# A change to a kernel

A Trainium2 kernel in raw Bass. Each change is traced through the code before it is run; then its result is given, and at the end why.

## The inputs

From the reference program:

~~~python
kernel_name = 'mk_adj_seq_d1_adj_512_18ca49'
_drawn_inputs = setup_inputs
def setup_inputs(seed: int = 0):
    np.random.seed(seed)
    _w = jnp.asarray
    def _rec_inputs():
        import jax
        import jax.numpy as jnp
        _gk = jax.random.key(seed)
        x = -0.0005207 + 1.001 * jax.random.normal(jax.random.fold_in(_gk, 1), (8192, 512), jnp.float32)
        _a = jax.random.bernoulli(jax.random.fold_in(_gk, 2), 0.00195312, (8192, 8192))
        adj = _a.astype(jnp.int32)
        return x, adj
    x, adj = _rec_inputs()
    def _L0_gnn_setup():
        import jax, jax.numpy as jnp
        import numpy as np
        N, DIM = (4096, 512)
        F_OUT = DIM // 8
        HID = int(DIM * 2.0)
        ALPHA = 0.2
        MASK_VAL = -9000000000000000.0
        def _layernorm(x, g, b, eps=1e-05):
            mu = x.mean(-1, keepdims=True)
            var = ((x - mu) ** 2).mean(-1, keepdims=True)
            return (x - mu) * jax.lax.rsqrt(var + eps) * g + b
        key = jax.random.key(seed)
        ks = jax.random.split(key, 8)
        x = jax.random.normal(ks[0], (N, DIM), jnp.float32)
        adj = jax.random.randint(ks[1], (N, N), 0, 2, jnp.int32)
        W = jax.random.normal(ks[2], (DIM, F_OUT), jnp.float32) * 0.1
        a = jax.random.normal(ks[3], (2 * F_OUT, 1), jnp.float32) * 0.1
        fc_w = jax.random.normal(ks[4], (DIM, F_OUT), jnp.float32) * 0.1
        fc_b = jnp.zeros((DIM,), jnp.float32)
        ln1_g = jnp.ones((DIM,), jnp.float32)
        ln1_b = jnp.zeros((DIM,), jnp.float32)
        ln2_g = jnp.ones((DIM,), jnp.float32)
        ln2_b = jnp.zeros((DIM,), jnp.float32)
        fc1_w = jax.random.normal(ks[5], (HID, DIM), jnp.float32) * 0.05
        fc1_b = jnp.zeros((HID,), jnp.float32)
        fc2_w = jax.random.normal(ks[6], (DIM, HID), jnp.float32) * 0.05
        fc2_b = jnp.zeros((DIM,), jnp.float32)
        return dict(x=x, adj=adj, W=W, a=a, fc_w=fc_w, fc_b=fc_b, ln1_g=ln1_g, ln1_b=ln1_b, ln2_g=ln2_g, ln2_b=ln2_b, fc1_w=fc1_w, fc1_b=fc1_b, fc2_w=fc2_w, fc2_b=fc2_b)
    _L0_gnn_all = _L0_gnn_setup()
    _L0_gnn_in = {k: v for k, v in _L0_gnn_all.items() if k in ('W', 'a', 'fc_w', 'fc_b', 'ln1_g', 'ln1_b', 'ln2_g', 'ln2_b', 'fc1_w', 'fc1_b', 'fc2_w', 'fc2_b', )}
    del _L0_gnn_all
    return {
        "x": x,
        "adj": adj,
        "L0_gnn_W": _L0_gnn_in["W"],
        "L0_gnn_a": _L0_gnn_in["a"],
        "L0_gnn_fc_w": _L0_gnn_in["fc_w"],
        "L0_gnn_fc_b": _L0_gnn_in["fc_b"],
        "L0_gnn_ln1_g": _L0_gnn_in["ln1_g"],
        "L0_gnn_ln1_b": _L0_gnn_in["ln1_b"],
        "L0_gnn_ln2_g": _L0_gnn_in["ln2_g"],
        "L0_gnn_ln2_b": _L0_gnn_in["ln2_b"],
        "L0_gnn_fc1_w": _L0_gnn_in["fc1_w"],
        "L0_gnn_fc1_b": _L0_gnn_in["fc1_b"],
        "L0_gnn_fc2_w": _L0_gnn_in["fc2_w"],
        "L0_gnn_fc2_b": _L0_gnn_in["fc2_b"],
    }
def setup_inputs(seed=0):
    import zlib
    import numpy as np
    out = dict(_drawn_inputs(seed))
    spreads = {'L0_gnn_fc_b': (0.0, 0.1),
     'L0_gnn_ln1_g': (1.0, 0.2),
     'L0_gnn_ln1_b': (0.0, 0.1),
     'L0_gnn_ln2_g': (1.0, 0.2),
     'L0_gnn_ln2_b': (0.0, 0.1),
     'L0_gnn_fc1_b': (0.0, 0.1),
     'L0_gnn_fc2_b': (0.0, 0.1)}
    factors = {}
    for name, (base, spread) in spreads.items():
        noise = np.random.default_rng([zlib.crc32(name.encode()), seed]).standard_normal(out[name].shape)
        drawn = base * np.exp(spread * noise) if base else spread * noise
        out[name] = jnp.asarray(drawn.astype(out[name].dtype))
    for name, factor in factors.items():
        out[name] = (out[name] * factor).astype(out[name].dtype)
    return out
~~~

## The kernel

This version passes the check below. Parts that the changes do not touch are left out, as marked.

~~~python
from contextlib import ExitStack
import concourse.bass as bass
from concourse import mybir
F32 = mybir.dt.float32
F32R = mybir.dt.float32r
BF16 = mybir.dt.bfloat16
I32 = mybir.dt.int32
I8 = mybir.dt.int8
U8 = mybir.dt.uint8
U32 = mybir.dt.uint32
FP8 = mybir.dt.float8e4
ALU = mybir.AluOpType
ACT = mybir.ActivationFunctionType
AX_X = mybir.AxisListType.X
RMAX = bass.bass_isa.ReduceOp.max
P = 128
Q = 32
SLOPE = 0.2
EPS = 1e-5
HEADROOM = 48.0
EDGE_BYTE = 0x40
EDGE_WORD = 0x40404040
class Steps:
    def __init__(self, eng, sem, before):
        self.eng, self.sem, self.n = eng, sem, before
    def did(self, ins):
        ins.then_inc(self.sem, 1)
        self.n = self.n + 1
    def wait(self):
        self.eng.wait_ge(self.sem, self.n)
def in_register(eng, value):
    return value if isinstance(value, int) else eng.snap(value)
def gat_layer(nc, x, adj, W, a, fc_wT, fc_b, ln1_g, ln1_b, ln2_g, ln2_b, fc1_wT, fc1_b, fc2_wT, fc2_b, out):
    N, D = x.shape
    F = W.shape[1]
    HID = fc1_wT.shape[1]
    KC = D // P
    HC = HID // P
    C1 = F + 1
    PART = 3 * C1
    NB = N // 512
    SUB = 4
    NBL = 16
    STG = 4
    QC = N // 4
    NT = N // P
    RING = 2
    BYTES = 2
    CR = 4
    def w_chunks(j):
        return range(j, j + 1) if j < 12 else range(2 * j - 12, min(2 * j - 10, 16))
    def act_chunks(n, b):
        return range(3 if isinstance(n, int) and n == 0 else 1 if b in (3, 4, 5) else 2, 4)
    EV = 14
    assert D == 512 and F == 64 and HID == 1024 and N == 8192
    s_dram = nc.dram_tensor("f_src_rows", [1, N], F32).ap()
    with ExitStack() as ctx:
        def sb(name, shape, dt):
            return ctx.enter_context(nc.sbuf_tensor(name, shape, dt))
        def sem(name):
            return ctx.enter_context(nc.semaphore(name))
        uv = sb("uv", [P, NT, 2 * PART], BF16)
        w1h = sb("w1h", [P, KC, HID], F32R)
        w1l = sb("w1l", [P, KC, HID], F32R)
        w2h = sb("w2h", [P, HC, D], F32R)
        w2l = sb("w2l", [P, HC, D], F32R)
# ... lines 67 to 72 left out
        xrows = sb("xrows", [P, SUB, D], F32)
        work = sb("work", [P, 2080], F32)
        xnext = sb("xnext", [P, 2, D], F32)
# ... lines 76 to 82 left out
        hT = sb("hT", [P, SUB * P], F32R)
        biases = sb("biases", [P, 2, D], F32)
        ident = sb("ident", [P, P], F32)
        ones = sb("ones", [P, P], F32)
# ... lines 87 to 93 left out
        b1c = sb("b1c", [P, HC], F32)
        lnc = sb("lnc", [P, 4, KC], F32)
        stat = sb("stat", [P, 4, 6], F32)
        mv = sb("mv", [P, 2, 4, 2], F32)
# ... lines 98 to 106 left out
        acc = ctx.enter_context(nc.psum_tensor("acc", [P, SUB, 512], F32))
        rowp = ctx.enter_context(nc.psum_tensor("rowp", [P, 2, 512], F32))
        turn = ctx.enter_context(nc.psum_tensor("turn", [P, 2, 512], F32))
        whs = edges[:, :, :].bitcast(F32).rearrange("p a b -> p (a b)").rearrange("p (t f) -> p t f", f=F)
        xin = [
            adj_ring[:, 0, :].bitcast(F32), adj_ring[:, 1, :].bitcast(F32),
            xrows[:, :, :].rearrange("p a b -> p (a b)"), work[:, 0:2048],
        ]
        xT = signs[:, :, :].bitcast(F32)
# ... lines 116 to 135 left out
        const_landed = sem("const_landed")
        late_landed = sem("late_landed")
        const_made = sem("const_made")
        prep_step = sem("prep_step")
# ... lines 140 to 163 left out
        fc_high = sem("fc_high")
        x_biased = sem("x_biased")
        out_biased = sem("out_biased")
        piece_landed = [sem(f"piece_landed{i}") for i in range(RING)]
        bytes_ready = sem("bytes_ready")
# ... lines 169 to 178 left out
        fc_done = sem("fc_done")
        x1_done = sem("x1_done")
        bn_done = sem("bn_done")
        aggr_done = sem("aggr_done")
        xhat2_ready = sem("xhat2_ready")
        var2_step = sem("var2_step")
        rstd2_ready = sem("rstd2_ready")
        h2_turned = sem("h2_turned")
        h2h_ready = sem("h2h_ready")
        h2l_ready = sem("h2l_ready")
        fc1_done = sem("fc1_done")
        gelu_done = sem("gelu_done")
        m_ready = sem("m_ready")
        fc2_done = sem("fc2_done")
        out_added = sem("out_added")
        stored = [sem(f"stored{i}") for i in range(2)]
        x_landed = sem("x_landed")
        w_landed = [sem(f"w_landed{i}") for i in range(4)]
        w_scaled = sem("w_scaled")
        w_high = sem("w_high")
        w_low = sem("w_low")
        c1_done = sem("c1_done")
        c1_ready = sem("c1_ready")
        CONSTS = 16 * 6
        block = ctx.enter_context(nc.Block())
        @block.sync
        def _(sp):
            def load_xin(b, u, quarters=(0, 1)):
                for q in quarters:
                    sp.dma_start(xin[u][Q * q:Q * q + Q, :],
                                 x[bass.ds(QC * q + P * b, P), :].rearrange("(p k) d -> p (k d)", k=4))\
                      .then_inc(xin_landed[u], 16)
            load_xin(0, 0)
            sp.dma_start(wraw, W.rearrange("(c p) f -> p c f", p=P)).then_inc(const_landed, 16)
            sp.dma_start(a_bc, a.to_broadcast([P, 2 * F])).then_inc(const_landed, 16)
            for i, v in enumerate((ln1_g, ln1_b, ln2_g, ln2_b)):
                sp.dma_start(lnc[:, i, :], v).then_inc(const_landed, 16)
            for u in range(1, 4):
                load_xin(u, u)
            sp.dma_start(b1c[:], fc1_b).then_inc(late_landed, 16)
            for i, v in enumerate((fc_b, fc2_b)):
                sp.dma_start(biases[:, i, :], v.to_broadcast([P, D])).then_inc(late_landed, 16)
            for h in range(2):
                sp.dma_start(fcs[F * h:F * h + F, :], fc_wT).then_inc(late_landed, 16)
            with sp.Fori(1, 4) as i:
                for u in range(4):
                    used = in_register(sp, 16 * i + (4 * u - 12))
# ... lines 226 to 233 left out
            def load_srows(n):
                sp.dma_start(srows[:, n % 2, :], s_dram[0:1, bass.ds(n * 512, 512)].to_broadcast([P, 512]))\
                  .then_inc(srow_landed, 16)
            load_srows(0)
            def load_piece(n, i):
                for q in (0, 1):
                    col = QC * q + 512 * (i // SUB)
                    sp.dma_start(adj_ring[Q * q:Q * q + Q, i % RING, :].rearrange("r (g c) -> r g c", g=4),
                                 adj[bass.ds(n * 512 + (i % SUB) * P, P), col:col + 512]
                                 .rearrange("(g r) c -> r g c", r=Q)).then_inc(piece_landed[i % RING], 16)
            def load_w(j):
                src = fc1_wT[P * (j // 2):P * (j // 2) + P, 512 * (j % 2):512 * (j % 2) + 512] if j < 8 \
                    else fc2_wT[P * (j - 8):P * (j - 8) + P, :]
                sp.dma_start(xrows[:, j % 4, :], src).then_inc(w_landed[j % 4], 16)
            for i in range(8):
                if i >= RING:
# ... lines 250 to 254 left out
            def load_x(m, p):
                sp.dma_start(xnext[:, :, :],
                             x[bass.ds(m * 512 + p * 256, 256), :].rearrange("(t p) d -> p t d", p=P))\
                  .then_inc(x_landed, 16)
            def store(m, p):
                sp.dma_start(out[bass.ds(m * 512 + p * 256, 256), :].rearrange("(t p) d -> p t d", p=P),
                             xrows[:, 2 * p:2 * p + 2, :]).then_inc(stored[p], 16)
            def ahead(n, j, last=False):
                if not (last and j >= 8):
                    due = in_register(sp, 16 * n + (j + 9 - RING))
                    sp.wait_ge(bytes_ready, due)
                    load_piece(n + (j + 8) // 16, (j + 8) % 16)
                if j == 4 and not last:
                    made = in_register(sp, 32 * n + 2)
                    sp.wait_ge(mask_step, made)
                    load_srows(n + 1)
            for j in range(16):
                ahead(0, j)
                for c in w_chunks(j - 1) if j else ():
                    if c < 12:
                        sp.wait_ge(w_low, c + 1)
                        load_w(c + 4)
            load_x(0, 0)
            def iteration(n, first=False, last=False):
                for j in range(16):
                    ahead(n, j, last)
                    if j == 2 and not first:
                        due = in_register(sp, 2 * n - 3)
                        sp.wait_ge(out_added, due)
                        store(n - 2, 0)
                    if j == 6:
                        due = in_register(sp, 4 * n - 2)
                        sp.wait_ge(x1_done, due)
                        load_x(n - 1, 1)
                    if j == 10 and not first:
                        due = in_register(sp, 2 * n - 2)
                        sp.wait_ge(out_added, due)
                        store(n - 2, 1)
                    if j == 13:
                        due = in_register(sp, 4 * n)
                        sp.wait_ge(x1_done, due)
                        load_x(n, 0)
            iteration(1, first=True)
            with sp.Fori(2, NB - 1) as n:
                iteration(n)
            iteration(NB - 1, last=True)
            sp.wait_ge(out_added, 2 * NB - 3)
            store(NB - 2, 0)
            sp.wait_ge(x1_done, 4 * NB - 2)
            load_x(NB - 1, 1)
            for p in range(2):
                if p:
                    sp.wait_ge(out_added, 2 * NB - 1)
                    store(NB - 1, 0)
                sp.wait_ge(out_added, 2 * NB - 2 + 2 * p)
                store(NB - 2 + p, 1)
            for p in range(2):
                sp.wait_ge(stored[p], 16 * NB)
        @block.gpsimd
        def _(pool):
# ... lines 315 to 320 left out
                               pattern=[[-1, P]], channel_multiplier=1).then_inc(const_made, 1)
            def inverse_of(b, s, used):
                pool.wait_ge(stats_done, b + 1)
                if used:
                    pool.wait_ge(xhat_act, 2 * b - 2)
                pool.tensor_tensor(rstd[:, s, :], mv[:, s, :, 1], eps[:], ALU.add)
                pool.tensor_tensor(shift[:, s, :], mv[:, s, :, 0], minus[:], ALU.mult).then_inc(var_step, 1)
                pool.wait_ge(var_step, 2 * b + 1)
                pool.tensor_tensor(rstd[:, s, :], rstd[:, s, :], mhalf[:], ALU.pow).then_inc(var_step, 1)
                pool.wait_ge(var_step, 2 * b + 2)
                pool.tensor_tensor(shift[:, s, :], shift[:, s, :], rstd[:, s, :], ALU.mult).then_inc(rstd_ready, 1)
            for b in range(2):
                inverse_of(b, b, False)
            with pool.Fori(1, NBL // 2) as i:
                for s in range(2):
                    inverse_of(2 * i + s, s, True)
            pool.wait_ge(table_step, 1)
            pool.partition_all_reduce(dmax[:, 1:2], dmax[:, 0:1], P, RMAX).then_inc(dmax_ready, 1)
            def scale_w(j):
                pool.wait_ge(c1_done, j + 1)
                pool.tensor_tensor(xrows[:, j % 4, :], xrows[:, j % 4, :],
                                   lnc[:, 2, j // 2:j // 2 + 1].to_broadcast([P, D]), ALU.mult).then_inc(w_scaled, 1)
            scale_w(0)
            for j in range(16):
                if j < 7:
                    scale_w(j + 1)
                pool.wait_ge(w_high, j + 1)
                hi, lo = (w1h, w1l) if j < 8 else (w2h, w2l)
                c, cols = (j // 2, slice(512 * (j % 2), 512 * (j % 2) + 512)) if j < 8 else (j - 8, slice(0, D))
                pool.tensor_tensor(lo[:, c, cols], xrows[:, j % 4, :], hi[:, c, cols].bitcast(F32), ALU.subtract)\
                    .then_inc(w_low, 1)
            def bias_x(m, p):
                pool.wait_ge(x_landed, 32 * m + (16 * p + 16))
                pool.tensor_tensor(xnext[:], xnext[:], biases[:, 0:1, :].to_broadcast([P, 2, D]), ALU.add)\
                    .then_inc(x_biased, 1)
            def layer_norm(m, p):
                for t in range(2):
                    h = 2 * p + t
                    pool.wait_ge(aggr_done, 4 * m + (h + 1))
                    pool.tensor_tensor(rstd2[:, t:t + 1], mv2[:, t, 1:2], eps[:, 0:1], ALU.add).then_inc(var2_step, 1)
                    pool.wait_ge(var2_step, 4 * m + (h + 1))
                    pool.tensor_tensor(rstd2[:, t:t + 1], rstd2[:, t:t + 1], mhalf[:, 0:1], ALU.pow)\
                        .then_inc(rstd2_ready, 1)
                pool.wait_ge(xhat2_ready, 4 * m + (2 * p + 2))
                xr = xrows[:, 2 * p:2 * p + 2, :]
                pool.tensor_tensor(xr, xr, biases[:, 1:2, :].to_broadcast([P, 2, D]), ALU.add).then_inc(out_biased, 1)
            pool.wait_ge(late_landed, 16 * 5)
            bias_x(0, 0)
            with pool.Fori(0, NB - 1) as m:
                layer_norm(m, 0)
                bias_x(m, 1)
                layer_norm(m, 1)
                bias_x(m + 1, 0)
            layer_norm(NB - 1, 0)
            bias_x(NB - 1, 1)
            layer_norm(NB - 1, 1)
        @block.scalar
        def _(act):
            def load_xin(b, u):
                for q in (2, 3):
                    act.dma_start(xin[u][Q * q:Q * q + Q, :],
                                  x[bass.ds(QC * q + P * b, P), :].rearrange("(p k) d -> p (k d)", k=4))\
                       .then_inc(xin_landed[u], 16)
            def load_piece(n, i):
                for q in (2, 3):
                    col = QC * q + 512 * (i // SUB)
                    act.dma_start(adj_ring[Q * q:Q * q + Q, i % RING, :].rearrange("r (g c) -> r g c", g=4),
                                  adj[bass.ds(n * 512 + (i % SUB) * P, P), col:col + 512]
                                  .rearrange("(g r) c -> r g c", r=Q)).then_inc(piece_landed[i % RING], 16)
            for u in range(4):
                load_xin(u, u)
            act.wait_ge(const_made, 1)
            act.activation(c1[:, 0:4], mhalf[:], ACT.Exp).then_inc(exp_table, 1)
            def move_xT(b, k):
                act.wait_ge(x_turned, 4 * b + (k + 1))
                act.activation(xT[:, k, :], turn[:, k % 2, :], ACT.Copy).then_inc(xT_ready, 1)
            def piece(b, u, first=False, more=True):
                act.wait_ge(rstd_ready, b + 1)
                for k in (2, 3):
                    xt = xin[u][:, D * k:D * k + D]
                    act.activation(xt, xt, ACT.Identity, scale=rstd[:, u % 2, k:k + 1], bias=shift[:, u % 2, k:k + 1])\
                       .then_inc(xhat_act, 1)
                if first:
                    act.wait_ge(prep_sums, 1)
                for k in range(4):
                    move_xT(b, k)
                if more:
                    load_xin(b + 4, u)
            for u in range(4):
                piece(u, u, first=(u == 0))
            with act.Fori(1, 3) as i:
                for u in range(4):
                    piece(4 * i + u, u)
# ... lines 414 to 418 left out
            act.activation(u_tab[:, :, 0], d_tab[:], ACT.Exp, bias=dmax[:, 2:3])
            act.activation(u_tab[:, :, 1], d_tab[:], ACT.Exp, scale=SLOPE, bias=dmax[:, 3:4]).then_inc(exps_done, 1)
            def parts(st):
                for t in range(2):
                    for v in range(2):
                        act.wait_ge(uv_rest, 6 * st + 2 * t + v + 1)
                        c = PART * v + C1 * t
                        act.activation(uv[:, 16 * st:16 * st + 16, c:c + C1], uf[v], ACT.Copy).then_inc(uv_part, 1)
            def load_next(n, i, last=False):
                if not (last and i + RING >= 16):
                    done = in_register(act, 16 * n + (i + 1))
                    act.wait_ge(bytes_ready, done)
                    load_piece(n + (i + RING) // 16, (i + RING) % 16)
            def to_bytes(n, i):
                slot, at = i % RING, i % BYTES
                act.wait_ge(piece_landed[slot], 64 * (8 * n + (i // RING + 1)))
                if not (isinstance(n, int) and n * 16 + i < BYTES):
                    act.wait_ge(turned, 16 * n + (i + 1 - BYTES))
                act.activation(byte_ring[:, at, :].bitcast(I8), adj_ring[:, slot, :], ACT.Sign, scale=-1.0, bias=0.5)\
                   .then_inc(bytes_ready, 1)
            def take_signs(n, b):
                if b == 0:
                    act.wait_ge(srow_landed, 16 * n + 16)
                if not (isinstance(n, int) and 16 * n + b < CR):
                    act.wait_ge(masks_used, 16 * n + (b + 1 - CR))
                    act.sem_inc(signs_begun, 1)
                for k in act_chunks(n, b):
                    last = act.activation(sbi[:, b % CR, :, k], srows[:, n % 2, :], ACT.Sign,
                                          bias=d_tab[:, 4 * b + k:4 * b + k + 1])
                last.then_inc(act_signs, 1)
# ... lines 449 to 452 left out
            parts(2)
            load_next(0, 0)
            load_next(0, 1)
            to_bytes(0, 2)
            to_bytes(0, 3)
            take_signs(0, 0)
            load_next(0, 2)
            load_next(0, 3)
            take_signs(0, 1)
            act.wait_ge(table_step, 8)
            act.activation(ab_tab[:], ab_tab[:], ACT.Exp).then_inc(exps_done, 1)
            take_signs(0, 2)
            act.activation(rstd[:, 0, :], mhalf[:], ACT.Gelu)
            to_bytes(0, 4)
            to_bytes(0, 5)
            parts(3)
            load_next(0, 4)
            def split_high(j):
                if j < 8:
                    act.wait_ge(w_scaled, j + 1)
                    high = w1h[:, j // 2, 512 * (j % 2):512 * (j % 2) + 512]
                else:
                    act.wait_ge(w_landed[j % 4], 16 * (j // 4 + 1))
                    high = w2h[:, j - 8, :]
                act.activation(high, xrows[:, j % 4, :], ACT.Copy).then_inc(w_high, 1)
            def move_hT(m, of=turn[:, 1, :]):
                act.wait_ge(h_turned, m + 1)
                act.activation(hT[:], of, ACT.Copy).then_inc(hT_ready, 1)
            def move_h2(m, p, t, of=turn[:, 1, :]):
                act.wait_ge(h2_turned, 4 * m + (2 * p + t + 1))
                act.activation(h2h[:, p, :, P * t:P * t + P], of.rearrange("p (c i) -> p c i", c=KC), ACT.Copy)\
                   .then_inc(h2h_ready, 1)
            def gelu(m, p, h, of=turn[:, 0, :]):
                act.wait_ge(fc1_done, 16 * m + (8 * p + h + 1))
                act.activation(m_f[:, h % 2, :], of[:, 0:256], ACT.Gelu, bias=c1[:, h:h + 1])
                act.activation(m_h[:, h % 2, :], of[:, 0:256], ACT.Gelu, bias=c1[:, h:h + 1])\
                   .then_inc(gelu_done, 1)
            def gelu_of_slot(n, j, halves):
                if j < 8 and halves > 1:
                    gelu(n - 2, 1, j)
                if j >= 8 and halves > 0:
                    gelu(n - 1, 0, j - 8)
            def chain(m, j):
                if j == 4:
                    move_hT(m)
                if j in (7, 8):
                    move_h2(m, 0, j - 7)
                if j in (14, 15):
                    move_h2(m, 1, j - 14)
            def slot(n, j, halves=2, last=False):
                if j >= 1:
                    gelu_of_slot(n, j - 1, halves)
                if halves:
                    chain(n - 1, j)
                if not (last and j >= 13):
                    take_signs(n + (j + 3) // 16, (j + 3) % 16)
                if not (last and j >= 11):
                    load_next(n + (j + 5) // 16, (j + 5) % 16, last)
                if not (last and j >= 10):
                    to_bytes(n + (j + 6) // 16, (j + 6) % 16)
                if j == 15:
                    gelu_of_slot(n, 15, halves)
            for j in range(16):
                slot(0, j, halves=0)
                for c in w_chunks(j):
                    split_high(c)
            act.wait_ge(c1_ready, 1)
            for j in range(16):
                slot(1, j, halves=1)
            with act.Fori(2, NB - 1) as n:
                for j in range(16):
                    slot(n, j)
            for j in range(16):
                slot(NB - 1, j, last=True)
            m = NB - 1
            for j in range(8):
                if j == 3:
# ... lines 530 to 540 left out
        def _(pe):
# ... lines 542 to 546 left out
            def project_x(b, u, k):
                pe.wait_ge(xT_ready, 4 * b + (k + 1))
                for c in range(KC):
                    mm = pe.matmul(rowp[:, u % 2, 66 * k:66 * k + 66], xT[:, k, P * c:P * c + P], wx[:, c, :],
                                   start=(k == 0 and c == 0), stop=(c == KC - 1), skip_group_check=True)
                if k == 3:
                    mm.then_inc(wh_done, 1)
            def piece(b, u, before):
                for k in range(4):
                    if k < 2:
                        pe.wait_ge(xhat_done, 2 * b + (k + 1))
                    else:
                        pe.wait_ge(xhat_act, 2 * b + (k - 1))
                    for c in range(KC):
# ... lines 561 to 570 left out
            for u in range(1, 4):
                piece(u, u, True)
            with pe.Fori(1, 4) as i:
                for u in range(4):
                    piece(4 * i + u, u, True)
# ... lines 576 to 599 left out
            def turn_h(m, to=turn[:, 1, :]):
                pe.wait_ge(evac_step, EV * m + EV)
                if not (isinstance(m, int) and m == 0):
                    pe.wait_ge(h2l_ready, 4 * m)
                for s in range(SUB):
                    mm = pe.transpose(to[:, P * s:P * s + P], hcat[:, s, :].bitcast(F32), ident[:])
                mm.then_inc(h_turned, 1)
            def fc(m, p, t, to=turn[:, 1, :]):
                if p == 0 and t == 0:
                    pe.wait_ge(hT_ready, m + 1)
                if p == 1 and t == 0:
                    pe.wait_ge(h2l_ready, 4 * m + 2)
                if t:
                    pe.wait_ge(x1_done, 4 * m + (2 * p + 1))
                rows = hT[:, P * (2 * p + t):P * (2 * p + t) + P]
                pe.matmul(to, rows, fch[:], start=True, stop=False)
                pe.matmul(to, rows, fcl[:], start=False, stop=True).then_inc(fc_done, 1)
            def turn_h2(m, p, t, to=turn[:, 1, :]):
                pe.wait_ge(xhat2_ready, 4 * m + (2 * p + t + 1))
                if t == 0:
                    pe.wait_ge(x1_done, 4 * m + (2 * p + 2))
                else:
                    pe.wait_ge(h2l_ready, 4 * m + (2 * p + 1))
                for c in range(KC):
                    mm = pe.transpose(to[:, P * c:P * c + P], xhat[:, t, P * c:P * c + P], ident[:])
                mm.then_inc(h2_turned, 1)
            def fc1(m, p, h, to=turn[:, 0, :], free=0):
                if h == 0:
                    pe.wait_ge(h2l_ready, 4 * m + (2 * p + 2))
                if not (isinstance(m, int) and m == 0 and p == 0 and h == 0):
                    pe.wait_ge(gelu_done, 16 * m + (8 * p + h - free))
                for c in range(KC):
                    w, wl = w1h[:, c, P * h:P * h + P], w1l[:, c, P * h:P * h + P]
                    pe.matmul(to[:, 0:256], w, h2h[:, p, c, :], start=(c == 0), stop=False)
                    pe.matmul(to[:, 0:256], w, h2l[:, p, c, :], start=False, stop=False)
                    mm = pe.matmul(to[:, 0:256], wl, h2h[:, p, c, :], start=False, stop=(c == KC - 1))
                mm.then_inc(fc1_done, 1)
            def fc2(m, p, h):
                pe.wait_ge(m_ready, 16 * m + (8 * p + h + 1))
                if h == 0 and not (isinstance(m, int) and m == 0 and p == 0):
                    pe.wait_ge(out_added, 2 * m + p)
                for t in range(2):
                    hi, lo = m_h[:, h % 2, P * t:P * t + P], m_l[:, h % 2, P * t:P * t + P]
                    pe.matmul(rowp[:, t, :], hi, w2h[:, h, :], start=(h == 0), stop=False)
                    pe.matmul(rowp[:, t, :], hi, w2l[:, h, :], start=False, stop=False)
                    mm = pe.matmul(rowp[:, t, :], lo, w2h[:, h, :], start=False, stop=(h == HC - 1))
                if h == HC - 1:
                    mm.then_inc(fc2_done, 1)
            def chain(m, j):
                if j == 3:
                    turn_h(m)
                if j in (4, 5):
                    fc(m, 0, j - 4)
                if j in (6, 7):
                    turn_h2(m, 0, j - 6)
                if j in (11, 12):
                    fc(m, 1, j - 11)
                if j in (13, 14):
                    turn_h2(m, 1, j - 13)
            def slot(n, j, halves=2):
                if j:
                    attend(n, j)
                if halves:
                    chain(n - 1, j)
                if j < 8 and halves > 1:
                    fc1(n - 2, 1, j)
                if j >= 8:
                    fc1(n - 1, 0, j - 8)
                if j == 0 and halves > 1:
                    fc2(n - 2, 0, 7)
                if 1 <= j < 9 and halves > 1:
                    fc2(n - 2, 1, j - 1)
                if j >= 9:
                    fc2(n - 1, 0, j - 9)
                if j == 0:
                    attend(n, j)
            def fc1_bias(j):
                pe.wait_ge(w_landed[j % 4], 16 * (j // 4 + 1))
                for i in range(4):
                    h = 4 * (j % 2) + i
                    mm = pe.matmul(rowp[:, 0, h:h + 1], xrows[:, j % 4, P * i:P * i + P], lnc[:, 3, j // 2:j // 2 + 1],
                                   start=(j == 0 and i == 0), stop=(j >= 6), skip_group_check=True)
                mm.then_inc(c1_done, 1)
            for b in range(16):
                if 1 <= b <= 8:
                    fc1_bias(b - 1)
                attend(0, b)
            pe.wait_ge(c1_ready, 1)
            pe.wait_ge(w_low, 16)
            for j in range(16):
                slot(1, j, halves=1)
# ... lines 691 to 724 left out
        def _(dve):
            def stats(b, i, u):
                dve.wait_ge(xin_landed[u], 64 * i + 64)
                for k in range(4):
                    last = dve.bn_stats(stat[:, k, :], xin[u][:, D * k:D * k + D])
                last.then_inc(stats_step, 1)
                dve.wait_ge(stats_step, b + 1)
                dve.sem_inc(aggr_begun, 1)
                for k in range(4):
                    last = dve.bn_aggr(mv[:, u % 2, k, :], stat[:, k, :])
                last.then_inc(stats_done, 1)
                dve.wait_ge(stats_done, b + 1)
# ... lines 737 to 754 left out
            def normalise(b, u):
                dve.wait_ge(rstd_ready, b + 1)
                for k in range(2):
                    xt = xin[u][:, D * k:D * k + D]
                    dve.tensor_scalar(xt, xt, mv[:, u % 2, k, 0:1], rstd[:, u % 2, k:k + 1], ALU.subtract, ALU.mult)\
                       .then_inc(xhat_done, 1)
            def keep_wh(b, u):
                dve.wait_ge(wh_done, b + 1)
                got = rowp[:, u % 2, 0:264].rearrange("p (k f) -> p k f", k=4)
                dve.tensor_tensor(whs[:, bass.ds(4 * b, 4), :], got[:, :, 0:F],
                                  crow[:, 0:F].unsqueeze(1).to_broadcast([P, 4, F]), ALU.add)
                dve.tensor_scalar(s_tab[:, bass.ds(4 * b, 4)], got[:, :, F], crow[:, F:F + 1], None, ALU.add)
                dve.tensor_scalar(d_tab[:, bass.ds(4 * b, 4)], got[:, :, F + 1], crow[:, F + 1:F + 2], None,
                                  ALU.add).then_inc(wh_ready, 1)
            def split_fc():
                dve.wait_ge(late_landed, 16 * 5)
                dve.tensor_copy(fch[:], fcs).then_inc(fc_high, 1)
                dve.wait_ge(fc_high, 1)
                dve.tensor_tensor(fcl[:], fcs, fch[:].bitcast(F32), ALU.subtract)
            for u in range(4):
# ... lines 775 to 779 left out
                if u:
                    keep_wh(u - 1, u - 1)
            with dve.Fori(1, 3) as i:
                for u in range(4):
                    b = 4 * i + u
# ... lines 785 to 796 left out
            tab.did(dve.tensor_reduce(dmax[:, 0:1], d_tab[:], AX_X, ALU.max))
            tab.did(dve.tensor_scalar(nd_tab[:], d_tab[:], -1.0, None, ALU.mult))
            dve.wait_ge(dmax_ready, 1)
            tab.did(dve.tensor_scalar(dmax[:, 2:3], dmax[:, 1:2], -1.0, HEADROOM, ALU.mult, ALU.add))
            tab.did(dve.tensor_scalar(dmax[:, 3:4], dmax[:, 1:2], -SLOPE, HEADROOM, ALU.mult, ALU.add))
            def uv_rows(st):
                for t in range(3):
                    for v in range(2):
                        us = u_tab[:, 16 * st:16 * st + 16, v:v + 1]
                        if t == 0:
                            dve.tensor_copy(uf[v][:, :, F:C1], us)
                            dve.tensor_tensor(uf[v][:, :, 0:F], whs[:, 16 * st:16 * st + 16, :],
                                              us.to_broadcast([P, 16, F]), ALU.mult).then_inc(uv_rest, 1)
                        else:
                            c = PART * v + C1 * (t - 1)
                            dve.wait_ge(uv_part, 4 * st + 2 * t + v - 1)
                            rest = uf[v] if t == 1 else uv[:, 16 * st:16 * st + 16, c + C1:c + 2 * C1]
                            dve.tensor_tensor(rest, uf[v], uv[:, 16 * st:16 * st + 16, c:c + C1], ALU.subtract)\
                               .then_inc(uv_rest, 1)
                dve.wait_ge(uv_rest, 6 * st + 6)
            def row_tables():
                dve.wait_ge(s_turned, 1)
                tab.did(dve.tensor_scalar(t_tab, turn[:, 0, 0:NT], dmax[:, 1:2], None, ALU.add))
                tab.wait()
                tab.did(dve.scalar_tensor_tensor(lt_tab, t_tab, SLOPE, t_tab, ALU.mult, ALU.max))
                tab.wait()
                tab.did(dve.tensor_tensor(ab_tab[:, :, 0], t_tab, lt_tab, ALU.subtract))
                tab.did(dve.scalar_tensor_tensor(ab_tab[:, :, 1], t_tab, SLOPE, lt_tab, ALU.mult, ALU.subtract))
                tab.did(dve.tensor_reduce(wsum[:], turn[:, 1, :].rearrange("p (t f) -> p f t", f=F), AX_X, ALU.add))
            def turn_piece(n, i):
                st = i // SUB
                dve.wait_ge(bytes_ready, 16 * n + (i + 1))
                if i % SUB == 0 and not (isinstance(n, int) and 16 * n + 4 * st < 8):
                    dve.wait_ge(masks_used, 16 * n + (4 * st - 4))
                g = 4 * (i % SUB)
                dst = edges[:, st % 2, :].rearrange("p (b g r) -> p g b r", b=4, r=Q)[:, g:g + 4, :, :]
                dve.transpose(dst, byte_ring[:, i % BYTES, :].bitcast(U32).rearrange("p (g b w) -> p g b w", g=4, b=4))\
                   .then_inc(turned, 1)
            def own_signs(n, b):
                if not (isinstance(n, int) and 16 * n + b < CR):
                    dve.wait_ge(masks_used, 16 * n + (b + 1 - CR))
                if b == 0:
                    dve.wait_ge(srow_landed, 16 * n + 16)
                for k in range(act_chunks(n, b).start):
                    last = dve.tensor_scalar(sbu[:, b % CR, :, k], srows[:, n % 2, :], nd_tab[:, 4 * b + k:4 * b + k + 1],
                                             float(EDGE_BYTE), ALU.is_lt, ALU.mult)
                last.then_inc(dve_signs, 1)
            def masks(n, b):
# ... lines 845 to 855 left out
            def sum_parts(m):
                ev = Steps(dve, evac_step, EV * m)
                dve.wait_ge(masks_used, 16 * m + 16)
                for s in range(SUB):
                    ev.did(dve.tensor_reduce(red[:, s, :, :], accp[:, s, :, :, :], AX_X, ALU.add))
            def attention_rows(m, half):
                ev = Steps(dve, evac_step, EV * m + (SUB + 5 * half))
                none, total, inverse = den[:, 0, :], den[:, 1, :], den[:, 2, :]
                if half:
                    ev.wait()
                    ev.did(dve.tensor_tensor(hp, none.unsqueeze(2).to_broadcast([P, SUB, F]),
                                             wsum[:].unsqueeze(1).to_broadcast([P, SUB, F]), ALU.mult))
                    ev.wait()
                    ev.did(dve.tensor_tensor(num[:, :, 0:F], num[:, :, 0:F], hp, ALU.add))
                    ev.wait()
                    ev.did(dve.tensor_tensor(hp, num[:, :, 0:F], inverse.unsqueeze(2).to_broadcast([P, SUB, F]),
                                             ALU.mult))
                    ev.wait()
                    ev.did(dve.tensor_copy(hcat[:, :, 0:F], hp))
                    ev.wait()
                    ev.did(dve.tensor_tensor(hcat[:, :, F:2 * F], hp, hcat[:, :, 0:F].bitcast(F32), ALU.subtract))
                    return
                ev.wait()
                ab = ab_tab[:, bass.ds(4 * m, 4), :].unsqueeze(3).to_broadcast([P, SUB, 2, C1])
                ev.did(dve.tensor_tensor(red, red, ab, ALU.mult))
                ev.wait()
                ev.did(dve.tensor_tensor(num, red[:, :, 0, :], red[:, :, 1, :], ALU.add))
                ev.wait()
                ev.did(dve.tensor_scalar(none, num[:, :, F], 0.0, None, ALU.is_equal))
                ev.wait()
                ev.did(dve.scalar_tensor_tensor(total, none, float(N), num[:, :, F], ALU.mult, ALU.add))
                ev.wait()
                ev.did(dve.reciprocal(inverse, total))
            def add_out(m, p):
                dve.wait_ge(out_biased, 2 * m + (p + 1))
                dve.wait_ge(fc2_done, 2 * m + (p + 1))
                xr = xrows[:, 2 * p:2 * p + 2, :]
                dve.tensor_tensor(xr, rowp[:, :, :], xr, ALU.add).then_inc(out_added, 1)
            def add_attention(m, p, t, of=turn[:, 1, :]):
                at = 4 * m + (2 * p + t + 1)
                if t == 0:
                    dve.wait_ge(x_biased, 2 * m + (p + 1))
                    if not (isinstance(m, int) and m == 0):
                        dve.wait_ge(stored[p], 16 * m)
                        dve.sem_inc(aggr_begun, 1)
                dve.wait_ge(fc_done, at)
                xr = xrows[:, 2 * p + t, :]
                dve.tensor_tensor(xr, of, xnext[:, t, :], ALU.add).then_inc(x1_done, 1)
                dve.wait_ge(x1_done, at)
                dve.bn_stats(stat[:, t, :], xr).then_inc(bn_done, 1)
                dve.wait_ge(bn_done, at)
                dve.sem_inc(aggr_begun, 1)
                dve.bn_aggr(mv2[:, t, :], stat[:, t, :]).then_inc(aggr_done, 1)
            def normalise2(m, p, t):
                dve.wait_ge(rstd2_ready, 4 * m + (2 * p + t + 1))
                dve.tensor_scalar(xhat[:, t, :], xrows[:, 2 * p + t, :], mv2[:, t, 0:1], rstd2[:, t:t + 1],
                                  ALU.subtract, ALU.mult).then_inc(xhat2_ready, 1)
            def low_h2(m, p, t, of=turn[:, 1, :]):
                dve.wait_ge(h2h_ready, 4 * m + (2 * p + t + 1))
                dve.tensor_tensor(h2l[:, p, :, P * t:P * t + P], of.rearrange("p (c i) -> p c i", c=KC),
                                  h2h[:, p, :, P * t:P * t + P].bitcast(F32), ALU.subtract).then_inc(h2l_ready, 1)
            def low_m(m, p, h):
                dve.wait_ge(gelu_done, 16 * m + (8 * p + h + 1))
                dve.tensor_tensor(m_l[:, h % 2, :], m_f[:, h % 2, :], m_h[:, h % 2, :].bitcast(F32), ALU.subtract)\
                   .then_inc(m_ready, 1)
            def slot(n, j, halves=2, last=False):
                m = n - 1
                def turns(*ahead):
                    for i in ahead:
                        if not (last and j + i >= 16):
                            turn_piece(n + (j + i) // 16, (j + i) % 16)
                def low_m_of(j):
                    if j < 8 and halves > 1:
                        low_m(n - 2, 1, j)
                    if j >= 8 and halves > 0:
                        low_m(n - 1, 0, j - 8)
                if j == 0 and halves > 1:
                    low_m(n - 2, 0, 7)
                if j == 1 and halves > 1:
                    add_out(n - 2, 0)
                if j == 9 and halves > 1:
                    add_out(n - 2, 1)
                if not (last and j >= 13):
                    own_signs(n + (j + 3) // 16, (j + 3) % 16)
                if halves:
                    if j in (7, 8):
                        low_h2(m, 0, j - 7)
                    if j in (14, 15):
                        low_h2(m, 1, j - 14)
                if j:
                    low_m_of(j - 1)
                if halves:
                    if j in (5, 6):
                        add_attention(m, 0, j - 5)
                    if j in (12, 13):
                        add_attention(m, 1, j - 12)
                if j % 4 == 0:
                    turns(4, 5)
                if j % 4 in (1, 2):
                    turns(5)
                if not (last and j >= 14):
                    masks(n + (j + 2) // 16, (j + 2) % 16)
                if halves:
                    if j < 2:
                        attention_rows(m, j)
                    if j in (5, 6):
                        normalise2(m, 0, j - 5)
                    if j in (12, 13):
                        normalise2(m, 1, j - 12)
                if j == 15:
                    sum_parts(n)
            dve.wait_ge(exps_done, 1)
            uv_rows(0)
            uv_rows(1)
            dve.wait_ge(wsum_done, 1)
            turn_piece(0, 0)
            turn_piece(0, 1)
            uv_rows(2)
            turn_piece(0, 2)
            turn_piece(0, 3)
            own_signs(0, 0)
            masks(0, 0)
            row_tables()
            own_signs(0, 1)
            masks(0, 1)
            own_signs(0, 2)
            uv_rows(3)
            for j in range(16):
                slot(0, j, halves=0)
                if j == 9:
                    dve.wait_ge(c1_done, 8)
                    dve.tensor_tensor(c1[:], rowp[:, 0, 0:HC], b1c[:], ALU.add).then_inc(c1_ready, 1)
            dve.wait_ge(exps_done, 2)
            for j in range(16):
                slot(1, j, halves=1)
            with dve.Fori(2, NB - 1) as n:
                for j in range(16):
                    slot(n, j)
            for j in range(16):
                slot(NB - 1, j, last=True)
            m = NB - 1
            low_m(m - 1, 0, 7)
            attention_rows(m, 0)
            attention_rows(m, 1)
            add_out(m - 1, 0)
            for j in range(8):
                if j in (5, 6):
                    add_attention(m, 0, j - 5, of=acc[:, (j - 1) % 2, :])
                    normalise2(m, 0, j - 5)
                if j == 7:
                    low_h2(m, 0, 0, of=acc[:, 2, :])
                low_m(m - 1, 1, j)
            low_h2(m, 0, 1, of=acc[:, 3, :])
            for j in range(8):
                if j == 1:
                    add_out(m - 1, 1)
                if j in (4, 5):
                    add_attention(m, 1, j - 4, of=acc[:, (j - 1) % 2, :])
                    normalise2(m, 1, j - 4)
                if j in (6, 7):
                    low_h2(m, 1, j - 6, of=acc[:, 2 + (j - 1) % 2, :])
                low_m(m, 0, j)
            for j in range(8):
                if j == 1:
                    add_out(m, 0)
                low_m(m, 1, j)
            add_out(m, 1)
_INS = ["x", "adj", "W", "a", "fc_wT", "fc_b", "ln1_g", "ln1_b", "ln2_g", "ln2_b", "fc1_wT", "fc1_b", "fc2_wT", "fc2_b"]
def kernel(x, adj, L0_gnn_W, L0_gnn_a, L0_gnn_fc_w, L0_gnn_fc_b, L0_gnn_ln1_g, L0_gnn_ln1_b, L0_gnn_ln2_g,
           L0_gnn_ln2_b, L0_gnn_fc1_w, L0_gnn_fc1_b, L0_gnn_fc2_w, L0_gnn_fc2_b):
    import numpy as np
    import concourse.bacc as bacc
    from concourse import mybir
    from concourse.bass_utils import run_bass_kernel_spmd
    def columns(v):
        return np.asarray(v).reshape(-1, 128).T
    given = dict(
        x=x, adj=adj, W=L0_gnn_W, a=np.asarray(L0_gnn_a).reshape(1, -1),
        fc_wT=np.asarray(L0_gnn_fc_w).T, fc_b=np.asarray(L0_gnn_fc_b).reshape(1, -1),
        ln1_g=columns(L0_gnn_ln1_g), ln1_b=columns(L0_gnn_ln1_b),
        ln2_g=columns(L0_gnn_ln2_g), ln2_b=columns(L0_gnn_ln2_b),
        fc1_wT=np.asarray(L0_gnn_fc1_w).T, fc1_b=columns(L0_gnn_fc1_b),
        fc2_wT=np.asarray(L0_gnn_fc2_w).T, fc2_b=np.asarray(L0_gnn_fc2_b).reshape(1, -1),
    )
    nc = bacc.Bacc("TRN2", target_bir_lowering=False, num_devices=1, dynamic_dma_scratch_size=1024)
    arrays, args = {}, []
    for name in _INS:
        v = np.ascontiguousarray(given[name])
        arrays[f"in_{name}"] = v
        args.append(nc.dram_tensor(f"in_{name}", v.shape, mybir.dt.from_np(v.dtype), kind="ExternalInput").ap())
    args.append(nc.dram_tensor("out_rows", arrays["in_x"].shape, mybir.dt.float32, kind="ExternalOutput").ap())
# ... lines 1047 to 1050 left out
~~~

## The check

Each version is built for the chip and then run in the instruction-level simulator with its race detector on. The run must end, and the outputs must be finite and agree with the reference within bounds. A version can fail by a data race, a semaphore race, a deadlock, NaN or inf, wrong values, a read of memory that it has not written, or a refusal by the build. The simulator fills memory that was never written with NaN and refuses most reads of bytes that still belong to an earlier tile. The race detector takes semaphore waits and drains, with what follows from them, as order. Queue order serves between TensorE's matmuls and transposes, except in the row-tile case below; on another engine it does not order a compute instruction's write after an earlier compute instruction's read, whatever the distance. It also counts as data races, when nothing orders them, two engines on one PSUM bank and 32-partition quadrant, reads included; two matmuls from different row tiles of one tiling mode into one bank and quadrant; and two Pool instructions in which different Q7 cores both read or both write the same 16 partitions, the cores being counted from each operand's start partition. A wait on an engine's compute instruction covers its earlier compute instructions. Most reads of SBUF or PSUM bytes last written under another tensor's name are refused, padding included.

## Change 1, to the kernel above

~~~diff
--- before.py
+++ after.py
@@ -194,7 +194,6 @@
         stored = [sem(f"stored{i}") for i in range(2)]
         x_landed = sem("x_landed")
         w_landed = [sem(f"w_landed{i}") for i in range(4)]
-        w_scaled = sem("w_scaled")
         w_high = sem("w_high")
         w_low = sem("w_low")
         c1_done = sem("c1_done")
@@ -273,6 +272,8 @@
                 for c in w_chunks(j - 1) if j else ():
                     if c < 12:
                         sp.wait_ge(w_low, c + 1)
+                        if c < 8:
+                            sp.wait_ge(c1_done, c + 1)
                         load_w(c + 4)
             load_x(0, 0)
             def iteration(n, first=False, last=False):
@@ -336,23 +337,6 @@
                     inverse_of(2 * i + s, s, True)
             pool.wait_ge(table_step, 1)
             pool.partition_all_reduce(dmax[:, 1:2], dmax[:, 0:1], P, RMAX).then_inc(dmax_ready, 1)
-            def scale_w(j):
-                pool.wait_ge(c1_done, j + 1)
-                pool.tensor_tensor(xrows[:, j % 4, :], xrows[:, j % 4, :],
-                                   lnc[:, 2, j // 2:j // 2 + 1].to_broadcast([P, D]), ALU.mult).then_inc(w_scaled, 1)
-            scale_w(0)
-            for j in range(16):
-                if j < 7:
-                    scale_w(j + 1)
-                pool.wait_ge(w_high, j + 1)
-                hi, lo = (w1h, w1l) if j < 8 else (w2h, w2l)
-                c, cols = (j // 2, slice(512 * (j % 2), 512 * (j % 2) + 512)) if j < 8 else (j - 8, slice(0, D))
-                pool.tensor_tensor(lo[:, c, cols], xrows[:, j % 4, :], hi[:, c, cols].bitcast(F32), ALU.subtract)\
-                    .then_inc(w_low, 1)
-            def bias_x(m, p):
-                pool.wait_ge(x_landed, 32 * m + (16 * p + 16))
-                pool.tensor_tensor(xnext[:], xnext[:], biases[:, 0:1, :].to_broadcast([P, 2, D]), ALU.add)\
-                    .then_inc(x_biased, 1)
             def layer_norm(m, p):
                 for t in range(2):
                     h = 2 * p + t
@@ -361,19 +345,9 @@
                     pool.wait_ge(var2_step, 4 * m + (h + 1))
                     pool.tensor_tensor(rstd2[:, t:t + 1], rstd2[:, t:t + 1], mhalf[:, 0:1], ALU.pow)\
                         .then_inc(rstd2_ready, 1)
-                pool.wait_ge(xhat2_ready, 4 * m + (2 * p + 2))
-                xr = xrows[:, 2 * p:2 * p + 2, :]
-                pool.tensor_tensor(xr, xr, biases[:, 1:2, :].to_broadcast([P, 2, D]), ALU.add).then_inc(out_biased, 1)
-            pool.wait_ge(late_landed, 16 * 5)
-            bias_x(0, 0)
-            with pool.Fori(0, NB - 1) as m:
+            with pool.Fori(0, NB) as m:
                 layer_norm(m, 0)
-                bias_x(m, 1)
                 layer_norm(m, 1)
-                bias_x(m + 1, 0)
-            layer_norm(NB - 1, 0)
-            bias_x(NB - 1, 1)
-            layer_norm(NB - 1, 1)
         @block.scalar
         def _(act):
             def load_xin(b, u):
@@ -468,13 +442,12 @@
             parts(3)
             load_next(0, 4)
             def split_high(j):
+                act.wait_ge(w_landed[j % 4], 16 * (j // 4 + 1))
                 if j < 8:
-                    act.wait_ge(w_scaled, j + 1)
-                    high = w1h[:, j // 2, 512 * (j % 2):512 * (j % 2) + 512]
+                    act.activation(w1h[:, j // 2, 512 * (j % 2):512 * (j % 2) + 512], xrows[:, j % 4, :], ACT.Copy,
+                                   scale=lnc[:, 2, j // 2:j // 2 + 1]).then_inc(w_high, 1)
                 else:
-                    act.wait_ge(w_landed[j % 4], 16 * (j // 4 + 1))
-                    high = w2h[:, j - 8, :]
-                act.activation(high, xrows[:, j % 4, :], ACT.Copy).then_inc(w_high, 1)
+                    act.activation(w2h[:, j - 8, :], xrows[:, j % 4, :], ACT.Copy).then_inc(w_high, 1)
             def move_hT(m, of=turn[:, 1, :]):
                 act.wait_ge(h_turned, m + 1)
                 act.activation(hT[:], of, ACT.Copy).then_inc(hT_ready, 1)
@@ -886,6 +859,25 @@
                 ev.did(dve.scalar_tensor_tensor(total, none, float(N), num[:, :, F], ALU.mult, ALU.add))
                 ev.wait()
                 ev.did(dve.reciprocal(inverse, total))
+            def split_low(j):
+                dve.wait_ge(w_high, j + 1)
+                raw = xrows[:, j % 4, :]
+                if j < 8:
+                    cols = slice(512 * (j % 2), 512 * (j % 2) + 512)
+                    dve.scalar_tensor_tensor(w1l[:, j // 2, cols], raw, lnc[:, 2, j // 2:j // 2 + 1],
+                                             w1h[:, j // 2, cols].bitcast(F32), ALU.mult, ALU.subtract)\
+                       .then_inc(w_low, 1)
+                else:
+                    dve.tensor_tensor(w2l[:, j - 8, :], raw, w2h[:, j - 8, :].bitcast(F32), ALU.subtract)\
+                       .then_inc(w_low, 1)
+            def bias_x(m, p):
+                dve.wait_ge(x_landed, 32 * m + (16 * p + 16))
+                dve.tensor_tensor(xnext[:], xnext[:], biases[:, 0:1, :].to_broadcast([P, 2, D]), ALU.add)\
+                   .then_inc(x_biased, 1)
+            def bias_out(m, p):
+                dve.wait_ge(xhat2_ready, 4 * m + (2 * p + 2))
+                xr = xrows[:, 2 * p:2 * p + 2, :]
+                dve.tensor_tensor(xr, xr, biases[:, 1:2, :].to_broadcast([P, 2, D]), ALU.add).then_inc(out_biased, 1)
             def add_out(m, p):
                 dve.wait_ge(out_biased, 2 * m + (p + 1))
                 dve.wait_ge(fc2_done, 2 * m + (p + 1))
@@ -962,6 +954,14 @@
                         normalise2(m, 0, j - 5)
                     if j in (12, 13):
                         normalise2(m, 1, j - 12)
+                    if j == 3:
+                        bias_x(m, 0)
+                    if j == 10:
+                        bias_x(m, 1)
+                    if j == 11:
+                        bias_out(m, 0)
+                if j == 2 and halves > 1:
+                    bias_out(m - 1, 1)
                 if j == 15:
                     sum_parts(n)
             dve.wait_ge(exps_done, 1)
@@ -982,6 +982,8 @@
             uv_rows(3)
             for j in range(16):
                 slot(0, j, halves=0)
+                for c in w_chunks(j):
+                    split_low(c)
                 if j == 9:
                     dve.wait_ge(c1_done, 8)
                     dve.tensor_tensor(c1[:], rowp[:, 0, 0:HC], b1c[:], ALU.add).then_inc(c1_ready, 1)
@@ -999,6 +1001,10 @@
             attention_rows(m, 1)
             add_out(m - 1, 0)
             for j in range(8):
+                if j == 2:
+                    bias_out(m - 1, 1)
+                if j == 3:
+                    bias_x(m, 0)
                 if j in (5, 6):
                     add_attention(m, 0, j - 5, of=acc[:, (j - 1) % 2, :])
                     normalise2(m, 0, j - 5)
@@ -1009,6 +1015,9 @@
             for j in range(8):
                 if j == 1:
                     add_out(m - 1, 1)
+                    bias_out(m, 0)
+                if j == 2:
+                    bias_x(m, 1)
                 if j in (4, 5):
                     add_attention(m, 1, j - 4, of=acc[:, (j - 1) % 2, :])
                     normalise2(m, 1, j - 4)
@@ -1018,6 +1027,7 @@
             for j in range(8):
                 if j == 1:
                     add_out(m, 0)
+                    bias_out(m, 1)
                 low_m(m, 1, j)
             add_out(m, 1)
 _INS = ["x", "adj", "W", "a", "fc_wT", "fc_b", "ln1_g", "ln1_b", "ln2_g", "ln2_b", "fc1_wT", "fc1_b", "fc2_wT", "fc2_b"]
~~~

### Trace

1. The diff in order.
- Semaphore `w_scaled` goes.
- SP: before `load_w(c + 4)`, `c1_done >= c + 1` is added for c < 8.
- Pool: `scale_w`, the `w_low` producer, `bias_x`, the `out_biased` producer and the wait on `late_landed` go. `layer_norm` keeps only the `rstd2` steps and runs in `Fori(0, NB)`.
- ACT: `split_high` waits for `w_landed`. For j < 8 it scales by `lnc[:, 2, j // 2]` into `w1h`.
- DVE: `split_low`, `bias_x` and `bias_out` are new.
- DVE slot: `bias_x` at j 3 and 10, `bias_out(m, 0)` at j 11, and `bias_out(m - 1, 1)` at j 2 when halves > 1.
- DVE block 0: `split_low(c)` follows each slot.
- DVE tail: the same calls are placed by hand.

2. Is a chunk of `xrows` overwritten too early? Raw chunk c has three readers: `fc1_bias(c)` (PE, c < 8), `split_high(c)` (ACT) and `split_low(c)` (DVE). `load_w(c + 4)` waits `w_low >= c + 1`. DVE increments it after `dve.wait_ge(w_high, j + 1)`, so the ACT and DVE reads are covered. The PE read used to be covered through `scale_w`, and `sp.wait_ge(c1_done, c + 1)` now covers it. Chunks 8 to 11 have no PE reader. The same waits keep `w_landed[j % 4]` from gaining a further increment before PE has met its wait. Closed.

3. Are the split values still right? `xrows` is no longer scaled in place. High is the float32r rounding of raw * g. Low is `raw * lnc - w1h` by `scalar_tensor_tensor`, with arguments in the order that `row_tables` uses (in0, scalar, in1, op0, op1). `fc1_bias` always read raw weights. For j >= 8 both halves use raw. The products agree to fp32 rounding.

4. Operand legality. `lnc[:, 2, c:c+1]` is a [P, 1] fp32 operand. The Trainium skill's ScalarE page allows scale as a per-partition pointer and lists a plain copy among ACT's work; its tables page says that the Copy id gets its own operand handling without naming a limit on scale. The printed code passes pointer scales with `Identity` and `Exp` has pointer bias, but none is passed with `Copy`. Here bias stays at its default, so only scale is a pointer. This is a residual doubt, not a finding. In the DVE form, raw, `w1h` and the scalar all start at partition 0, so the skill's different-quadrant hang does not arise. DVE may read `w1h` through an F32 bitcast, as Pool did.

5. Who orders the `lnc` load before ACT's read? It is one of the six DMAs on `const_landed`, with `CONSTS = 16 * 6`. ACT's `first` piece waits `prep_sums`, and ACT later waits many DVE increments. The wait on `const_landed` itself is in left-out lines. The projection constants need two of the six DMAs on that semaphore, and only the full count says that they have landed.

6. Does `split_low` close a wait cycle in block 0? DVE after slot(0, j) waits `w_high = j + 1`. ACT reaches that after its slot(0, j), whose `to_bytes(j + 6)` needs `turned = j + 5`.
- j = 0: piece 4 is turned in DVE slot 0.
- j = 1: piece 5, in slot 0.
- j = 2: piece 6, in slot 1.
- j = 3: piece 7, in slot 2.
- j = 4: piece 8, in slot 4, before `split_low(4)`.
ACT's `take_signs(j + 3)` needs `masks_used = j`, hence masks made by DVE slot j - 3. Piece j + 6 is loaded by SP at its trip j - 2, past the wait on `w_low = j - 3`, which DVE reached earlier.

7. The last trips. `w_chunks(12)` is 12, 13 and `w_chunks(13)` is 14, 15. SP loads 12 at j = 9, 13 at j = 10, 14 at j = 11, 15 at j = 12. The trip j = 12 needs `bytes_ready = 19`, from ACT slot 12 before its splits. It then needs `w_low = 12`, after DVE slot 11. ACT reads 14 and 15 after slot 13. SP's added `c1_done = c + 1` needs PE only through `attend(0, c)`, whose masks came at DVE slot c - 2. DVE's `c1_done >= 8` at j = 9 needs chunk 7, loaded at SP j = 4. Inside `attend` and `masks` some lines are left out. No cycle is seen.

8. `bias_x` counts. `load_x(0, 0)` follows SP's first loop, whose last `ahead` needs `bytes_ready = 22`. ACT gives that in slot 15 after `turned = 20`, which DVE slot 14 gives. DVE slot(1, 3) then meets 16. In slot n, m = n - 1: `load_x(m, 1)` follows `x1_done >= 4m + 2` (DVE j = 6). DVE waits 32m + 32 at j = 10 and uses it at j = 12. `load_x(m + 1, 0)` follows `x1_done = 4m + 4` (j = 13), and the next slot waits at j = 3. SP reaches j = 6 once ACT slot 6 has finished its bytes. No cycle.

9. `out_biased` order. `bias_out(m, 0)` in slot m + 1, j = 11 makes 2m + 1. `bias_out(m, 1)` in slot m + 2, j = 2 makes 2m + 2. `add_out(m, 0)` in slot m + 2, j = 1 needs 2m + 1, and `add_out(m, 1)` at j = 9 needs 2m + 2. Slot 1 has halves = 1, so it skips j = 2 correctly. The next overwrite of `xrows[:, 2:4]` is at j = 12, behind `stored[1]`.

10. The tail, m = NB - 1 = 15. `add_out(14, 0)` needs 29, made in slot 15. `bias_out(14, 1)` makes 30 and `bias_x(15, 0)` waits 496, both in loop one. SP then sees `x1_done = 62` and loads the second half. In loop two, `add_out(14, 1)` needs 30, `bias_out(15, 0)` makes 31, and `bias_x(15, 1)` waits 512 before the use at j = 4. In loop three, `add_out(15, 0)` needs 31, then 32 is made for the last `add_out`. All are met.

11. Did removed Pool waits guard anything else? Pool's wait on `xhat2_ready` also kept `rstd2` from being rewritten before `normalise2` had read it. Now Pool waits `aggr_done = 4m + h + 1`, an increment on a DVE instruction after the previous half's `normalise2`. A wait on it covers those reads.

12. DVE's own write-after-read on `mv2` and `stat` used to pass through Pool's `x_biased`. That increment now comes from DVE's `bias_x`, after the reads, and `dve.wait_ge(x_biased, ...)` still stands, so it covers them. For m = 0, `xrows` was last read by `split_low(12..15)`, also before that wait; ACT's reads are behind `w_high` and PE's behind `c1_done = 8`. `bias_out` waits `xhat2_ready = 4m + 2p + 2`, covering the `bn_stats` and `normalise2` reads. Closed.

13. `biases` landing: Pool's `late_landed` wait is gone, but `split_fc` on DVE waits `16 * 5`. Its call is in left-out lines and must precede the printed slots, since `fch` is needed in slot 1. Closed as far as printed.

14. `split_high(0)` no longer waits for `c1_done`. Could `w1h` share bytes with `uf`, still read in `uv_rows(3)`? ACT's slot(0, 0) waits `turned = 5`, which DVE gives after `uv_rows(3)`. Harmless either way.

15. Weighing. No race, cycle or wrong count was found. The riskiest new access is the SP reload of `xrows` under PE's `fc1_bias` read, closed by `sp.wait_ge(c1_done, c + 1)`; next is the rewrite of `rstd2`, closed by `aggr_done`. The remaining doubt is the pointer scale on `Copy`. The forecast is a pass.

Verdict before the run: it passes the check (chance of passing: 87 in 100).

### Result

The version passed the check. It also gave the right result on a Trainium2 chip.

## Why change 1 passed

A near version failed with a data race:

~~~text
RaceCondition: Single-core race (core 0)
WRITE(xrows) without proper synchronization with prior op READ(xrows) which is PE instruction #558, but this WRITE is only synchronized with PE instructions through #557. The current op is SDMA packets on HWDGE queue of SP (qSPDynamicHW) engines 0,1,2,3,4,5,6,7,8,9,10,11,12,13,14,15 (#73 on engine 0).
Prior Instruction I-2766 :  PE Matmult wait:S[w_landed0]>=16 out=[dt.float32@rowp_set:[[1024, 128], [1, 1]]] in=[dt.float32@lnc_set+12:[[16, 128], [1, 1]], dt.float32@xrows_set:[[2048, 128], [1, 128]]] start_tensor_calc=True stop_tensor_calc=False tile_size=(128, 128) tile_position=(0, 0) 
[cut]
~~~

From that version to this one:

~~~diff
--- before.py
+++ after.py
@@ -273,4 +273,6 @@
                     if c < 12:
                         sp.wait_ge(w_low, c + 1)
+                        if c < 8:
+                            sp.wait_ge(c1_done, c + 1)
                         load_w(c + 4)
             load_x(0, 0)
~~~

The easiest place to break is the reuse of `xrows` for the weight chunks. Chunk c has three readers: `fc1_bias(c)` on PE for c < 8, `split_high(c)` on ACT, and now `split_low(c)` on DVE. Before the change, `scale_w` waited on `c1_done` and led through `w_scaled` and `w_high` to `w_low`, so SP's `sp.wait_ge(w_low, c + 1)` also covered PE.

The change cuts that path. `w_low` now follows from `w_high`, which needs only `w_landed`. The added `sp.wait_ge(c1_done, c + 1)` restores the PE edge before `load_w(c + 4)`.

The near version lacks exactly those two lines. Its message names a PE read waiting on `w_landed0` >= 16, with `lnc_set+12` and `xrows_set` at no offset. That matches `fc1_bias(0)` at i = 0, since `lnc[:, 3, 0]` is element 12. The racing SP write is likely `load_w(4)` into `xrows[:, 0, :]`; the message gives no offset for it. It is ordered with PE only through #557, while the read is #558.

The deciding rule, from the check's text and the message, is that a DMA overwrite needs waits or drains that cover every earlier compute reader.

The trace in hindsight. The forecast was right. Step 2 decided it: it names the three readers and the wait that covers PE. The near version's message confirms that this wait is needed. One count, in step 5, does not hold; it does not bear on the verdict. Recounted and holding: `turned = j + 5`, `bytes_ready` 19 and 22, `x1_done = 62`, `x_landed` 496 and 512, and `out_biased` 29 to 32.

The passing run settles step 4's doubt about a pointer scale on `ACT.Copy`: the build accepts it and the chip gave right results. Steps 5 and 13 rested on left-out lines: the `const_landed` wait and the call of `split_fc`. Step 5's "two of the six DMAs" is too low: the printed steps before the projection apply only mean and rstd, so its constants must take in `ln1_g` and `ln1_b` beside `W` and `a`, four of the six. Its point that only the full count says that they have landed still holds. Steps 6 and 7 leave parts of `attend` and `masks` unseen; the run ended, so no deadlock arose.

To carry over. When a change takes a stage out of a semaphore chain that guards a reused SBUF buffer, list every reader of the old contents and check that the DMA's waits still reach each one, including a side reader such as PE whose order had come only through the removed stage.
